# A change to a kernel

A Trainium2 kernel in raw Bass. Each change is traced through the code before it is run; then its result is given, and at the end why.

## The inputs

The reference program's inputs, by name, type and shape:

~~~text
x: float32 [8, 112, 256]
ctx_1024: float32 [8, 375, 256]
g_xattn: float32 [2]
g_ffn: float32 [2]
L0_xattn_Wq: float32 [256, 256]
L0_xattn_Wkv: float32 [256, 512]
L0_xattn_Wp: float32 [256, 256]
L0_xattn_bp: float32 [256]
L0_xattn_ln_g: float32 [16]
L0_xattn_ln_b: float32 [16]
L0_ffn_weight: float32 [256, 256]
L0_ffn_aux_weight1: float32 [256, 256]
L0_ffn_aux_weight2: float32 [256, 256]
L0_ffn_bias: float32 [256]
L1_xattn_Wq1: float32 [256, 512]
L1_xattn_Wk1: float32 [256, 512]
L1_xattn_Wv1: float32 [256, 512]
L1_xattn_Wk2: float32 [256, 512]
L1_xattn_Wv2: float32 [256, 512]
L1_xattn_Wo: float32 [512, 256]
L1_xattn_bo: float32 [256]
L1_ffn_gate_w: float32 [8, 256]
L1_ffn_gate_up_proj: float32 [8, 2048, 256]
L1_ffn_down_proj: float32 [8, 256, 1024]
~~~

## The kernel

This version passes the check below. Parts that the changes do not touch are left out, as marked.

~~~python
import numpy as np
import concourse.bass as bass
from concourse import mybir
from contextlib import ExitStack
F = mybir.dt.float32
FR = mybir.dt.float32r
I32 = mybir.dt.int32
U32 = mybir.dt.uint32
ALU = mybir.AluOpType
ACT = mybir.ActivationFunctionType
AX = mybir.AxisListType
NB, NQ, NC, D = 8, 112, 375, 256
H0, H1 = 16, 8
NT = NB * NQ
NE, NI = 8, 1024
KT1 = [(0, 112), (112, 125), (237, 125), (362, 125)]
KT0 = [(0, 125), (125, 125), (250, 125)]
EPS = 1e-5
class Queue:
    def __init__(self, sem):
        self.sem, self.n, self.items, self.guard = sem, 0, [], []
    def put(self, make, *waits):
        self.n += 1
        self.items.append((make, flat(waits), (self.sem, 1)))
        return (self.sem, self.n)
    def dma(self, count, make, *waits):
        count.n += 16
        self.items.append((make, flat(waits), (count.sem, 16)))
        return (count.sem, count.n)
    def control(self, make):
        self.items.append((make, None, None))
    def issue(self, eng):
        seen = [{}]
        for make, waits, inc in self.items:
            if waits is None:
                make(eng, seen)
                continue
            for sem, value in waits:
                if seen[-1].get(sem.name, 0) < value:
                    eng.wait_ge(sem, value)
                    seen[-1][sem.name] = value
            make(eng).then_inc(*inc)
def f_(ap):
    return ap.bitcast(F)
def matmul3(e, out, a, b, start, stop):
    (ah, al), (bh, bl) = a, b
    e.matmul(out, ah, bh, start=start, stop=False)
    e.matmul(out, ah, bl, start=False, stop=False)
    return e.matmul(out, al, bh, start=False, stop=stop)
class Count:
    def __init__(self, sem):
        self.sem, self.n = sem, 0
def flat(x):
    if x is None:
        return []
    if isinstance(x, list) or (isinstance(x, tuple) and not (len(x) == 2 and isinstance(x[1], int))):
        return [t for y in x for t in flat(y)]
    return [x]
class Ring:
    def __init__(self, slots):
        self.slots, self.idle, self.free = list(slots), list(range(len(slots))), [[] for _ in slots]
    def take(self):
        k = self.idle.pop(0)
        return self.slots[k], self.free[k], k
    def release(self, k, *tokens):
        self.free[k] = flat(tokens)
        self.idle.append(k)
def build(nc, A, out):
    ctx = ExitStack()
    with ctx:
        def sb(name, shape, dt=F):
            return ctx.enter_context(nc.sbuf_tensor(name, shape, dt))
        def sem(name):
            return ctx.enter_context(nc.semaphore(name))
        def overlay(size, *groups):
            made = {}
            for group in groups:
                with ExitStack() as own:
                    for name, n, dt in group:
                        made[name] = own.enter_context(nc.sbuf_tensor(name, [128, n], dt))
            sb(groups[0][0][0] + "_all", [128, size])
            return made
        pe, act, dve, pool, sp = (Queue(sem(n)) for n in ("s_pe", "s_act", "s_dve", "s_pool", "s_sp"))
        ps = ctx.enter_context(nc.psum_tensor("ps", [128, 8, 512], F))
        ident = sb("ident", [128, 128])
        X = sb("X", [NQ, NB, D])
        XN = sb("XN", [NQ, NB, D])
        st = sb("st", [NQ, NB, 6])
        mv = sb("mv", [NQ, NB, 2])
        ve = sb("ve", [NQ, NB])
        rstd = sb("rstd", [NQ, NB])
        mhalf = sb("mhalf", [128, 48])
# ... lines 93 to 95 left out
        B = overlay(30720,
# ... lines 97 to 104 left out
        def tile(name, *shape):
            a = B[name][0:shape[0], :]
            if len(shape) == 3:
                a = a.rearrange("p (a b) -> p a b", a=shape[1])
            if len(shape) == 4:
                a = a.rearrange("p (a b c) -> p a b c", a=shape[1], b=shape[2])
            return a
        CT, ZT = tile("CT", 128, 2, 3000), tile("ZT", 128, 1024)
        QM = [tile(f"QM{i}", 128, H0, NQ) for i in range(2)]
# ... lines 114 to 116 left out
        KK = [tile(f"KK{i}", 128, 8, 488) for i in range(2)]
        QL = [tile(f"QL{i}", 128, 2, 8, NQ) for i in range(2)]
        VV = [tile(f"VV{i}", 125, 4, 512) for i in range(2)]
        W1 = {n: tile(n, 128, 2, 512) for n in w1n}
        WO = tile("WO", 128, 4, 256)
        WR, WL = [B[f"WR{i}"] for i in range(3)], [B[f"WL{i}"] for i in range(3)]
        WH = [B[f"WH{i}"] for i in range(2)]
        WS, XGf = overlay(3584, [("WS", 3584, F)], [("XGf", 2048, FR)]).values()
        XTf, XTo = overlay(1792, [("XT", 1792, F)], [("XTo", 1536, FR)]).values()
        XT = XTf[:, :].rearrange("p (a b) -> p a b", a=2)
        def cols(o, a, b):
            return WS[:, o:o + a * b].rearrange("p (a b) -> p a b", a=a)
        Wq0, Wkv, Wp = cols(0, 2, 256), cols(512, 2, 512), cols(1536, 2, 256)
        FW = [cols(2048 + 512 * i, 2, 256) for i in range(3)]
        GW = sb("GW", [128, 2, NE])
# ... lines 132 to 134 left out
        PF = sb("P", [128, 1536])
        P = PF[0:NQ, :].rearrange("p (a b) -> p a b", a=3)
        PT = sb("PT", [128, 8, 448])
# ... lines 138 to 147 left out
        def load(q, make, *waits):
            nsem[0] += 1
            return q.dma(Count(sem(f"s_in{nsem[0]}")), make, *waits)
        l_x = load(sp, lambda e: e.dma_start(X[:, :, :], A["x"].rearrange("b p d -> p b d")))
        l_wq = load(sp, lambda e: e.dma_start(Wq0[:, :, :], A["L0_xattn_Wq"].rearrange("(k p) n -> p k n", p=128)))
# ... lines 153 to 170 left out
        xs = nc.dram_tensor("xs", [NE * NT, D], F).ap()
        ys = nc.dram_tensor("ys", [NE * NT, D], F).ap()
# ... lines 173 to 175 left out
        def zero_fill(*waits):
            for dst in (xs, ys):
                dz = dst.rearrange("(p r) d -> p (r d)", p=128)
                for i in range(14):
                    t = sp.dma(n_z, lambda e, i=i, dz=dz: e.dma_start(dz[:, i * 1024:(i + 1) * 1024], ZT), c_z, waits)
            zeroed.append(t)
# ... lines 182 to 187 left out
        c = dve.put(lambda e: e.tensor_copy(mk[:, 0:1], mi[:, 1:2]), c)
        c = dve.put(lambda e: e.tensor_scalar(mk[:, 1:2], mk[:, 0:1], 1.0 / 16, None, ALU.mult), c)
        c_mk = dve.put(lambda e: e.tensor_scalar(mk[:, 0:1], mk[:, 1:2], -1.0, 1.0, ALU.mult, ALU.add), c)
        c_tb = dve.put(lambda e: e.memset(ps[:, 2:4, :], 0.0))
        c_v1, c_kp = [], []
        for i in range(2):
            c = pool.put(lambda e, i=i: e.memset(V0[i], 0.0))
            v0h = V0[i].rearrange("p b (h d) -> p (b h) d", d=32)
            c_v1.append(pool.put(lambda e, v0h=v0h: e.memset(v0h[:, :, 16:17], 1.0), c))
            c_kp.append(dve.put(lambda e, i=i: e.tensor_copy(K0[i][:, :, 375:376], ZT[:, 0:8].unsqueeze(2)), c_z))
        c_tg = act.put(lambda e: e.activation(tg[:, :], gt[:, :], ACT.Tanh), l_gx, l_gf)
        c_g4 = dve.put(lambda e: e.tensor_scalar(G4, G, 4.0, None, ALU.mult), l_gb)
        c_b4 = dve.put(lambda e: e.tensor_scalar(B4, Bt, 4.0, None, ALU.mult), l_gb2)
        def center(W, load_tok):
            toks = []
            for k in range(2):
                w = W[:, k, 0:256].rearrange("p (h d) -> p h d", d=16)
                s, u = S2[:, 0:16], S2[:, 16:32]
                a = dve.put(lambda e, w=w, s=s: e.tensor_reduce(s, w, AX.X, ALU.add), load_tok, toks)
                b = dve.put(lambda e, s=s, u=u: e.tensor_scalar(u, s, 1.0 / 16, None, ALU.mult), a, toks)
                c = dve.put(lambda e, w=w, u=u: e.tensor_tensor(
                    w, w, u.unsqueeze(2).to_broadcast([128, 16, 16]), ALU.subtract), b)
                toks = [c]
            return toks
# ... lines 212 to 216 left out
        def later(fn):
            pending.append(fn)
        def run_pending():
            now, pending[:] = pending[:], []
            for fn in now:
                fn()
        def norm_stats(b, *waits):
            a = dve.put(lambda e: e.bn_stats(st[:, b, :], X[:, b, :]), waits)
            a = dve.put(lambda e: e.bn_aggr(mv[:, b, :], st[:, b, :]), a, waits)
            a = pool.put(lambda e: e.tensor_scalar(ve[:, b:b + 1], mv[:, b, 1:2], EPS, None, ALU.add), a)
            rsw[b] = pool.put(lambda e: e.tensor_tensor(rstd[:, b:b + 1], ve[:, b:b + 1], mhalf[0:NQ, 0:1], ALU.pow),
                              a, c_mh)
        def norm_apply(b):
            xnw[b] = dve.put(lambda e: e.tensor_scalar(XN[:, b, :], X[:, b, :], mv[:, b, 0:1], rstd[:, b:b + 1],
                                                       ALU.subtract, ALU.mult), rsw[b], xnr.get(b))
        def transposed(b):
            bk, fr, r = misc.take()
            for k in range(2):
                t = pe.put(lambda e, k=k: e.transpose(ps[:, bk, k * NQ:(k + 1) * NQ],
                                                      XN[:, b, k * 128:(k + 1) * 128], ident[0:NQ, 0:NQ]),
                           xnw[b], fr, c_id)
            xnr[b] = t
            def copied():
                c = act.put(lambda e: e.activation(XT[:, :, b * NQ:(b + 1) * NQ],
                                                   ps[:, bk, 0:2 * NQ].rearrange("p (k n) -> p k n", k=2), ACT.Copy),
                            t, xtr.get(b))
                misc.release(r, c)
                xtw[b] = c
            later(copied)
# ... lines 246 to 248 left out
        def head_norm(get, n, g, be_, store):
            st_ = {}
            def products():
                bk, r, t = get()
                k, kfr, rk = knq.take()
                i, fr, ri = sqq.take()
                def squares():
                    a = act.put(lambda e: e.activation(sq[0:n, i, :], ps[0:n, bk, 0:256], ACT.Square), t, fr)
                    c = act.put(lambda e: e.activation(kn[0:n, k, :], ps[0:n, bk, 0:256], ACT.Copy), t, kfr)
                    misc.release(r, a, c)
                    def stats():
                        b = dve.put(lambda e: e.tensor_reduce(
                            ss[0:n, i, :], sq[0:n, i, :].rearrange("p (h d) -> p h d", d=16), AX.X, ALU.add), a, fr)
                        d = pool.put(lambda e: e.tensor_scalar(sv[0:n, i, :], ss[0:n, i, :], 1.0 / 16, EPS,
                                                               ALU.mult, ALU.add), b, fr)
                        d = pool.put(lambda e: e.tensor_tensor(sr[0:n, i, :], sv[0:n, i, :], mhalf[0:n, 0:16],
                                                               ALU.pow), d, c_mh)
                        st_["sq"] = (i, ri, k, rk, b, c, d)
                    later(stats)
                later(squares)
            def scaled():
                i, ri, k, rk, b, c, d = st_["sq"]
                v = kn[0:n, k, :].rearrange("p (h d) -> p h d", d=16)
                a = dve.put(lambda e: e.tensor_tensor(
                    v, v, sr[0:n, i, :].unsqueeze(2).to_broadcast([n, 16, 16]), ALU.mult), c, d)
                sqq.release(ri, a, b)
                a = pool.put(lambda e: e.tensor_tensor(kn[0:n, k, :], kn[0:n, k, :], g[0:n, :], ALU.mult),
                             a, l_gb, c_g4)
                a = pool.put(lambda e: e.tensor_tensor(kn[0:n, k, :], kn[0:n, k, :], be_[0:n, :], ALU.add),
                             a, l_gb2, c_b4)
                st_["kn"] = (k, rk, a)
            def parts():
                k, rk, a = st_["kn"]
                s, hfr, rs = hlq.take()
                x = kn[0:n, k, :].rearrange("p (g d) -> p g d", d=32).unsqueeze(2).to_broadcast([n, 8, 2, 32])
                if g is G:
                    o = KHL[0:n, s, :, :].rearrange("p g (r v d) -> p g r v d", r=2, v=2)
                    hi, lo = o[:, :, :, 0, :], o[:, :, :, 1, :]
                else:
                    o = KHL[0:n, s, :, :].rearrange("p g (v r d) -> p g v r d", r=2, v=2)
                    hi, lo = o[:, :, 0, :, :], o[:, :, 1, :, :]
                a = act.put(lambda e: e.activation(hi.bitcast(FR), x, ACT.Copy), a, hfr)
                def low():
                    c = dve.put(lambda e: e.tensor_tensor(lo, x, hi, ALU.subtract), a, hfr)
                    knq.release(rk, a, c)
                    store([a, c], s, rs)
                later(lambda: later(low))
            return products, scaled, parts
        events = {}
        def at(step, fn):
            events.setdefault(step, []).append(fn)
        def kv_plan(b):
            buf = b % 2
            qk[b], vv[b] = [], []
            lct = l_ct[0 if b < 1 else 1]
            hl = {}
            def key_products(j):
                off = b * NC + j * 125
                bk, fr, r = misc.take()
                for k in range(2):
                    t = pe.put(lambda e, k=k: e.matmul(ps[0:125, bk, 0:256], CT[:, k, off:off + 125],
                                                       Wkv[:, k, 0:256], start=(k == 0), stop=(k == 1)),
                               lct, w_kv, fr)
                return bk, r, t
            def query_products():
                bk, fr, r = misc.take()
                for k in range(2):
                    t = pe.put(lambda e, k=k: e.matmul(ps[0:NQ, bk, 0:256], XT[:, k, b * NQ:(b + 1) * NQ],
                                                       Wq0[:, k, :], start=(k == 0), stop=(k == 1)),
                               xtw[b], w_q, fr)
                xtr[b] = t
                return bk, r, t
            def values(j):
                off = b * NC + j * 125
                bk, fr, r = misc.take()
                for k in range(2):
                    t = pe.put(lambda e, k=k: e.matmul(ps[0:125, bk, 0:256], CT[:, k, off:off + 125],
                                                       Wkv[:, k, 256:512], start=(k == 0), stop=(k == 1)),
                               lct, w_kv, fr)
                def copied():
                    v = act.put(lambda e: e.activation(
                        V0[buf][:, j, :].rearrange("p (h d) -> p h d", d=32)[:, :, 0:16],
                        ps[0:125, bk, 0:256].rearrange("p (h d) -> p h d", d=16), ACT.Copy),
                        t, c_v1, vfree[b - 2] if b > 1 else None)
                    misc.release(r, v)
                    vv[b].append(v)
                later(copied)
            def spread(j, c):
                tok, s, rs = hl[j]
                m = NQ if j is None else 125
                bk, fr, r = misc.take()
                for g in range(4):
                    t = pe.put(lambda e, g=g: e.transpose(ps[:, bk, g * m:(g + 1) * m], KHL[0:m, s, 4 * c + g, :],
                                                          ident[0:m, 0:m]), tok, fr)
                if c:
                    hlq.release(rs, t)
                src = ps[:, bk, 0:4 * m].rearrange("p (g n) -> p g n", g=4)
                free_ = sfree.get(b - 2)
                def copied():
                    if j is None:
                        qv = QM[buf].rearrange("p (g w) n -> p g w n", w=2)
                        w = [act.put(lambda e: e.activation(qv[:, 4 * c:4 * c + 4, 0, :], src, ACT.Copy,
                                                            scale=mk[:, 0:1]), t, c_mk, free_)]
                        def second():
                            w.append(dve.put(lambda e: e.tensor_scalar(
                                qv[:, 4 * c:4 * c + 4, 1, :], src, mk[:, 1:2], None, ALU.mult), t, c_mk, w, free_))
                            misc.release(r, w)
                            qk[b].extend(w)
                        later(second)
                        return
                    o = K0[buf][:, 4 * c:4 * c + 4, j * 125:(j + 1) * 125]
                    if c == 0:
                        w = act.put(lambda e: e.activation(o, src, ACT.Copy), t, free_)
                    else:
                        w = dve.put(lambda e: e.tensor_copy(o, src), t, free_)
                    misc.release(r, w)
                    qk[b].append(w)
                later(copied)
            base = H0 * (b - 1)
            for j, when in ((0, -8), (1, -4), (None, 0), (2, 4)):
                get = query_products if j is None else (lambda j=j: key_products(j))
                n, g, be_ = (NQ, G4, B4) if j is None else (125, G, Bt)
                steps = head_norm(get, n, g, be_, lambda tok, s, rs, j=j: hl.update({j: (tok, s, rs)}))
                for fn, d in zip(steps, (0, 5, 7)):
                    at(base + when + d, fn)
                for c in range(2):
                    at(base + when + 10 + c, lambda j=j, c=c: spread(j, c))
            at(base - 4, lambda: norm_stats(b, l_x))
            at(base - 3, lambda: norm_apply(b))
            at(base - 2, lambda: transposed(b))
            for j, when in enumerate((5, 8, 13)):
                at(base + when, lambda j=j: values(j))
        def kv1_gen(b, over):
            n, buf = NB + b, b % 2
            kf = [sfree[n - 2], over]
            qk[n], vv[n] = [], []
            xb = XT[:, :, b * NQ:(b + 1) * NQ]
            if b < 2:
                qk[n].append(dve.put(lambda e: e.tensor_copy(KK[buf][:, :, 487:488], mhalf[:, 0:8].unsqueeze(2)),
                                     kf, c_mh))
            for f in range(4):
                bk, fr, r = misc.take()
                for k in range(2):
                    t = pe.put(lambda e, k=k, f=f, bk=bk: e.matmul(
                        ps[:, bk, NQ:487], W1["Wk2"][:, k, f * 128:(f + 1) * 128], CT[:, k, b * NC:(b + 1) * NC],
                        start=(k == 0), stop=(k == 1)), fr, l_w1["Wk2"], l_ct)
                for k in range(2):
                    t = pe.put(lambda e, k=k, f=f, bk=bk: e.matmul(
                        ps[:, bk, 0:NQ], W1["Wk1"][:, k, f * 128:(f + 1) * 128], xb[:, k, :],
                        start=(k == 0), stop=(k == 1)), fr, l_w1["Wk1"], xtw[b])
                def copied(f=f, bk=bk, r=r, t=t):
                    half_ = [(slice(64 * i, 64 * i + 64), slice(64 - 64 * i, 128 - 64 * i)) for i in range(2)]
                    a = [act.put(lambda e, i=i, hi=hi: e.activation(
                        KK[buf][hi, 2 * f + i, 0:487], ps[hi, bk, 0:487], ACT.Copy), t, kf)
                        for i, (hi, lo) in enumerate(half_)]
                    c = [dve.put(lambda e, i=i, hi=hi, lo=lo: e.tensor_tensor(
                        KK[buf][lo, 2 * f + i, 0:487], ps[hi, bk, 0:487], f_(KK[buf][hi, 2 * f + i, 0:487]),
                        ALU.subtract), a[i], kf) for i, (hi, lo) in enumerate(half_)]
                    qk[n].extend(a + c)
                    misc.release(r, c)
# ... lines 409 to 411 left out
            for f in range(4):
                for k in range(2):
                    t = pe.put(lambda e, k=k, f=f, bk=bk: e.matmul(
                        ps[:, bk, f * NQ:(f + 1) * NQ], W1["Wq1"][:, k, f * 128:(f + 1) * 128], xb[:, k, :],
                        start=(k == 0), stop=(k == 1)), fr, l_w1["Wq1"], xtw[b])
            qf = [kf, vfree[n - 2]] if b == 0 else kf
            def q_copied(bk=bk, r=r, t=t):
                for i in range(2):
# ... lines 420 to 432 left out
            yield
            vf = [vfree[n - 2], over, zeroed]
            for j in range(4):
                bk, fr, r = misc.take()
                rows = NQ if j == 0 else 125
                for k in range(2):
                    if j == 0:
# ... lines 440 to 442 left out
                        xtr[b] = t
                    else:
                        off = b * NC + (j - 1) * 125
                        t = pe.put(lambda e, k=k, bk=bk, off=off: e.matmul(
                            ps[0:125, bk, :], CT[:, k, off:off + 125], W1["Wv2"][:, k, :],
                            start=(k == 0), stop=(k == 1)), fr, l_w1["Wv2"], l_ct)
                def v_copied(j=j, bk=bk, r=r, t=t, rows=rows):
                    c = act.put(lambda e: e.activation(VV[buf][0:rows, j, :], ps[0:rows, bk, :], ACT.Copy), t, vf)
                    misc.release(r, c)
                    vv[n].append(c)
                later(v_copied)
                yield
        SR, TR = Ring([0, 1]), Ring([2, 3])
        PR, PTR = Ring([0, 1, 2]), Ring(range(8))
        MR = Ring([0, 1, 2])
# ... lines 458 to 460 left out
        HA = S2[:, 2048:2496].rearrange("p (i c n) -> p i c n", i=2, c=2)
        HB = S2[:, 2496:2944].rearrange("p (i c n) -> p i c n", i=2, c=2)
        def shape_of(n):
            return (0, n, H0, KT0, 4, NC) if n < NB else (1, n - NB, H1, KT1, 2, NQ + NC)
        def stage_s(n, h):
            layer, b, heads, kts, group, nk = shape_of(n)
            buf = b % 2
            bk, fr, r = SR.take()
            if layer == 0:
                t = pe.put(lambda e: e.matmul(ps[0:NQ, bk, 0:376], QM[buf][:, h, :], K0[buf][:, h // 2, :],
                                              start=True, stop=True), fr, qk[n], c_kp)
            else:
                for v in range(2):
                    t = pe.put(lambda e, v=v: e.matmul(ps[0:NQ, bk, 0:488], QL[buf][:, v, h, :], KK[buf][:, h, :],
# ... lines 475 to 481 left out
            if layer == 0:
                a = act.put(lambda e: e.activation(P[:, p, 0:nk], ps[0:NQ, bk, 0:nk], ACT.Exp,
                                                   bias=nm[:, m:m + 1]), a, pfr)
            else:
                a = act.put(lambda e: e.activation(P[:, p, 0:nk], ps[0:NQ, bk, 0:nk], ACT.Exp,
                                                   bias=nm[:, m:m + 1], accum_out=rsum[:, buf, h:h + 1]),
# ... lines 488 to 491 left out
        def stage_t(n, h):
            layer, _, _, kts = shape_of(n)[:4]
            a, p, pr = info[("p", n, h)]
            bk, fr, r = TR.take()
            for j, (o, w) in enumerate(kts):
                t = pe.put(lambda e, j=j, o=o, w=w: e.transpose(
                    ps[0:w, bk, j * NQ:(j + 1) * NQ], P[:, p, o:o + w], ident[0:NQ, 0:NQ]), a, fr, c_tb)
# ... lines 499 to 501 left out
            if h % 2 == 0 or (layer == 0 and h % 4 != 1):
                c = act.put(lambda e: e.activation(PT[0:125, s, 0:w], ps[0:125, bk, 0:w], ACT.Copy), t, pfr)
            else:
                c = dve.put(lambda e: e.tensor_copy(PT[0:125, s, 0:w], ps[0:125, bk, 0:w]), t, pfr)
            TR.release(r, c)
            info[("t", n, h)] = (c, s, sr_)
        def stage_v(n, h0):
            layer, b, heads, kts, group, nk = shape_of(n)
            buf = b % 2
            if layer == 0:
                for j, (o, w) in enumerate(kts):
                    for i in range(group):
                        h = h0 + i
                        c, s, sr_ = info[("t", n, h)]
                        t = pe.put(lambda e, j=j, i=i, s=s, h=h: e.matmul(
                            ps[32 * i:32 * i + 32, 4, (h // 4) * NQ:(h // 4) * NQ + NQ],
                            V0[buf][:, j, h * 32:h * 32 + 32], PT[0:125, s, j * NQ:(j + 1) * NQ],
                            start=(j == 0), stop=(j == 2), tile_position=(0, 32 * i)), c, obfree[0], vv[n])
            else:
                for i in range(group):
                    h = h0 + i
                    c, s, sr_ = info[("t", n, h)]
                    for j, (o, w) in enumerate(kts):
                        t = pe.put(lambda e, j=j, s=s, h=h, w=w: e.matmul(
                            ps[0:NQ, 4, h * 64:(h + 1) * 64], PT[0:w, s, j * NQ:(j + 1) * NQ],
# ... lines 527 to 530 left out
            if h0 + group == heads:
                vfree[n] = t
                return tail_gen(n, t)
            return None
        def residual(b, bk, bi, gi, t, r, tanh=False):
            i = b % 2
# ... lines 537 to 539 left out
            def added(a=a):
                a = dve.put(lambda e: e.scalar_tensor_tensor(X[:, b, :], tt[:, i, :], tg[0:NQ, gi:gi + 1],
                                                             X[:, b, :], ALU.mult, ALU.add), a, c_tg, xnw[b])
                ttf[i] = a
                norm_stats(b, a)
            def tanhed():
                c = act.put(lambda e: e.activation(tt[:, i, :], tt[:, i, :], ACT.Tanh), a)
                later(lambda: added(c))
            if tanh:
                later(tanhed)
            else:
                added()
        def tail_gen(n, t):
# ... lines 553 to 599 left out
            yield
            for _ in range(2 if layer == 0 else 0):
                yield
            norm_apply(b)
            yield
            transposed(b)
# ... lines 606 to 613 left out
            for stage, dst, free_ in ((0, HA[:, i], haf), (1, HB[:, i], hbf)):
# ... lines 615 to 624 left out
                if stage == 0:
                    xtr[b] = t
                else:
                    haf[i] = t
                cur, src = c, dst
# ... lines 630 to 639 left out
            yield
            for _ in range(2 if layer == 0 else 0):
                yield
            norm_apply(b)
            yield
            transposed(b)
        R = {n: sb("r_" + n, [NQ, NB, NE]) for n in ("p", "e1", "o1", "e2", "o2", "p2", "m", "t", "u")}
        r1 = {n: sb("q_" + n, [NQ, NB]) for n in ("mx", "z", "v1", "v2", "a", "b", "w1", "w2", "s1", "s2", "d")}
        i1, i2 = sb("i1", [NQ, NB], U32), sb("i2", [NQ, NB], U32)
        cnt = sb("cnt", [NQ, NE], I32)
        dec = sb("dec", [NQ, NE])
        ebase = sb("ebase", [NQ, NE])
        base_ = sb("base", [NQ, 2, NE])
        ebi = sb("ebi", [NQ, 2, NE], I32)
        tri, ones = sq[0:NQ, 0, 0:NQ], sq[0:NQ, 1, 0:NQ]
        n_sc = Count(sem("s_scatter"))
        con, base_tok, scattered, w_toks = {}, [None], [None], []
        V = lambda f, *w: dve.put(f, *w)
        def router_constants():
            c1 = pool.put(lambda e: e.iota(ebi[:, 0, :], pattern=[[NT, NE]], base=0, channel_multiplier=0))
            c2 = pool.put(lambda e: e.iota(ebi[:, 1, :], pattern=[[-1, NE]], base=NE, channel_multiplier=0))
            c1 = pool.put(lambda e: e.tensor_copy(ebase[:, :], ebi[:, 0, :]), c1)
            con["dec"] = pool.put(lambda e: e.tensor_copy(dec[:, :], ebi[:, 1, :]), c2)
            base_tok[0] = pool.put(lambda e: e.tensor_copy(base_[:, 0, :], ebase[:, :]), c1)
            con["ones"] = c3 = pool.put(lambda e: e.memset(ones[:, :], 1.0), qk[NB - 1])
            con["tri"] = pool.put(lambda e: e.affine_select(out=tri[:, :], in_=ones[:, :], compare_op=ALU.is_ge,
                                                            fill=0.0, base=-1, pattern=[[1, NQ]],
                                                            channel_multiplier=-1), c3)
        def route(b):
# ... lines 669 to 675 left out
            a = V(lambda e: e.tensor_reduce(q["mx"], ps[0:NQ, bk, 0:8], AX.X, ALU.max), t)
            a = V(lambda e: e.tensor_scalar(r["t"], ps[0:NQ, bk, 0:8], q["mx"], None, ALU.subtract), a)
            misc.release(rr, a)
            a = act.put(lambda e: e.activation(r["u"], r["t"], ACT.Exp), a)
            yield
            a = V(lambda e: e.tensor_reduce(q["z"], r["u"], AX.X, ALU.add), a)
            a = V(lambda e: e.reciprocal(q["d"], q["z"]), a)
            a = V(lambda e: e.tensor_scalar(r["p"], r["u"], q["d"], None, ALU.mult), a)
            def first_of(src, v, eq, mx, oh, a):
                a = V(lambda e: e.tensor_reduce(v, src, AX.X, ALU.max), a)
                a = V(lambda e: e.scalar_tensor_tensor(eq, src, v, dec[:, :], ALU.is_equal, ALU.mult), a, con["dec"])
                a = V(lambda e: e.tensor_reduce(mx, eq, AX.X, ALU.max), a)
                return V(lambda e: e.tensor_scalar(oh, eq, mx, None, ALU.is_equal), a)
            a = first_of(r["p"], q["v1"], r["e1"], q["a"], r["o1"], a)
            a = V(lambda e: e.scalar_tensor_tensor(r["p2"], r["o1"], -2.0, r["p"], ALU.mult, ALU.add), a)
# ... lines 691 to 716 left out
            for i_, tok in zip((i1, i2), slots):
                scattered[0] = pool.dma(n_sc, lambda e, i_=i_: e.indirect_dma_start(
                    xs, bass.IndirectOffsetOnAxis(ap=i_[:, b:b + 1], axis=0), XN[:, b, :], None),
                    tok, xnw[b], zeroed)
        lag_t, lag_v = 2, 4
        items = [(n, h) for n in range(2 * NB) for h in range(shape_of(n)[2])]
        first = {n: items.index((n, 0)) for n in range(2 * NB)}
        for b in range(NB):
            kv_plan(b)
        at(first[1] + 1, lambda: zero_fill(qk[1]))
        for b in range(NB):
            g, base = [None], first[NB + b - 1]
            def begin(b=b, g=g):
                g[0] = kv1_gen(b, qk[NB - 1] if b < 2 else [])
            def more(g=g):
                next(g[0], None)
            whens = (0, 2, 4, 5, 7, 9, 10, 12, 14) if b == 0 else (0, 1, 2, 3, 4, 4, 5, 6, 7)
            at(base + whens[0], begin)
            for w in whens:
                at(base + w, more)
        at(first[NB] + 1, router_constants)
        pre_free = []
        at(first[2 * NB - 1], lambda: pre_free.append((pe.sem, pe.n)))
        tails = []
        for s in range(min(events), len(items) + lag_v + 1):
# ... lines 742 to 746 left out
            if 0 <= s - lag_v < len(items):
                n2, h2 = items[s - lag_v]
                group = shape_of(n2)[4]
                if h2 % group == group - 1:
                    g = stage_v(n2, h2 - group + 1)
                    if g is not None:
                        next(g)
                        tails.append(g)
            for g in list(tails):
                if next(g, 0) == 0:
                    tails.remove(g)
            for fn in events.get(s, ()):
                fn()
        big_free = [vfree[2 * NB - 1]]
        wfree_ = {i: pre_free if i < 5 else big_free for i in range(6)}
        while tails or pending:
            run_pending()
            for g in list(tails):
                if next(g, 0) == 0:
                    tails.remove(g)
        big_free = [(pe.sem, pe.n)]
        wfree_[5] = big_free
        xt3 = list(xtw.values())
        ln3 = list(xnw.values())
        w_sem = [Count(sem(f"s_wg{i}")) for i in range(9)]
        wraw, wl = {}, {}
        wread = {}
        def load_expert(e_):
            i = e_ % 3
            for c, (o, n, src) in enumerate(((0, 2048, A["gupT"][e_, :, 0:2048]), (2048, 2048, A["gupT"][e_, :, 2048:4096]),
                                             (4096, 2048, A["dwnT"][e_]))):
                wraw[(e_, c)] = sp.dma(w_sem[3 * i + c], lambda e, o=o, n=n, src=src: e.dma_start(WR[i][:, o:o + n], src),
                                       wfree_[min(3 * e_ + c, 5)] if e_ < 2 else big_free, wread.get(e_ - 3))
        def split_piece(e_, c, first_=False):
            cs = slice(c * 1024, (c + 1) * 1024)
            w, l, h = WR[e_ % 3][:, cs], WL[e_ % 3][:, cs], WH[e_ % 2][:, cs]
            a = act.put(lambda e: e.activation(h, w, ACT.Copy), wraw[(e_, c // 2)], wread.get(e_ - 2))
            q = pool if c % 2 and not first_ else dve
            b = q.put(lambda e: e.tensor_tensor(l, w, f_(h), ALU.subtract), a)
            wl.setdefault(e_, {})[c] = b
        load_expert(0)
        load_expert(1)
        load_expert(2)
        n_tok = V(lambda e: e.tensor_tensor(cnt[:, :], base_[:, 0, :], ebase[:, :], ALU.subtract), base_tok[0])
        sct = scattered[0]
        n_xg = [Count(sem(f"s_xg{i}")) for i in range(5)]
        n_y = [Count(sem(f"s_y{i}")) for i in range(4)]
        begun = [(dve.sem, dve.n), (act.sem, act.n)]
        PTf = PT[:, :, :].rearrange("p a b -> p (a b)")
        HS = PTf[:, 0:1024]
        SG, H32 = (PTf[:, o:o + 1024].rearrange("p (a b) -> p a b", a=2) for o in (1024, 2048))
        HT = HTf[:, 0:3072].rearrange("p (j v n) -> p j v n", j=3, v=2)
        HTo = (HTf[:, 3072:4096], XTo[:, 0:1024])
        XGT = XGf[:, :].rearrange("p (j v n) -> p j v n", j=2, v=2)
        XGTo = XTo[:, 1024:1536].rearrange("p (v n) -> p v n", v=2)
        YS = cols(2048, 4, 256)
        XG = PF[:, 0:1280].rearrange("p (a b) -> p a b", a=5)
        pairs, slots_h = Ring([(0, 1), (2, 3), (4, 7)]), Ring([0, 1, 2])
        halves = Ring([0, 1])
        ybank = [list(begun), list(begun)]
        for ring in (pairs, slots_h, halves):
            ring.free = [list(begun) for _ in ring.free]
        xgfree, xtf, ysf, tl, unit = {}, {}, {}, {}, {}
        def tile_load(row, xi):
            return sp.dma(n_xg[xi], lambda e: e.dma_start(XG[:, xi, :], xs[row:row + 128, :]),
                          sct, xgfree.get(xi), big_free)
        def load_pair(e_):
            tl[e_] = [tile_load(e_ * NT + t_ * 128, 2 * (e_ % 2) + t_) for t_ in range(2)]
        def x_in(e_):
            j = e_ % 2
            (bk, _), fr, r = pairs.take()
            for t_ in range(2):
                for k in range(2):
                    t = pe.put(lambda e, k=k, t_=t_: e.transpose(
                        ps[:, bk, k * 256 + t_ * 128:k * 256 + t_ * 128 + 128],
                        XG[:, 2 * j + t_, k * 128:(k + 1) * 128], ident[:, :]), tl[e_], fr)
                xgfree[2 * j + t_] = t
            a = act.put(lambda e: e.activation(XGT[:, j, 0, :], ps[:, bk, :], ACT.Copy), t, xtf.get(j), begun)
            c = dve.put(lambda e: e.tensor_tensor(XGT[:, j, 1, :], ps[:, bk, :], f_(XGT[:, j, 0, :]), ALU.subtract),
                        a, xtf.get(j))
            pairs.release(r, c)
            tl[("x", e_)] = [a, c]
        def up(e_, dc):
            j = e_ % 2
            banks, fr, r = pairs.take()
            for part_ in range(2):
                for c2 in range(2):
                    for k in range(2):
                        o = k * 2048 + part_ * 1024 + (2 * dc + c2) * 128
                        t = pe.put(lambda e, k=k, o=o, part_=part_, c2=c2: matmul3(
                            e, ps[:, banks[part_], c2 * 256:(c2 + 1) * 256],
                            [WH[e_ % 2][:, o:o + 128], WL[e_ % 3][:, o:o + 128]],
                            [XGT[:, j, v, k * 256:(k + 1) * 256] for v in range(2)], k == 0, k == 1),
                            tl[("x", e_)], fr, wl[e_][o // 1024])
                if part_ == 0:
                    tgate = t
            if dc == 3:
                xtf[j] = t
            i, hfr, rh = halves.take()
            s_ = act.put(lambda e: e.activation(SG[:, i, :], ps[:, banks[0], :], ACT.Silu), tgate, hfr)
            m = dve.put(lambda e: e.tensor_tensor(H32[:, i, :], SG[:, i, :], ps[:, banks[1], :], ALU.mult),
                        s_, t, hfr)
            pairs.release(r, s_, m)
            unit[(e_, dc)] = (i, rh, m)
        def up_split(e_, dc):
            i, rh, m = unit[(e_, dc)]
            s_, fr, r = slots_h.take()
            a = act.put(lambda e: e.activation(HT[:, s_, 0, :], H32[:, i, :], ACT.Copy), m, fr)
            c = dve.put(lambda e: e.tensor_tensor(HT[:, s_, 1, :], H32[:, i, :], f_(HT[:, s_, 0, :]), ALU.subtract),
                        a, fr)
            halves.release(rh, a, c)
            unit[(e_, dc)] = (s_, r, [a, c])
        def down(e_, dc):
            s_, r, toks = unit[(e_, dc)]
            last = []
            for t_ in range(2):
                for c2 in range(2):
                    o, w = c2 * 256 + t_ * 128, 4096 + (2 * dc + c2) * 256
                    t = pe.put(lambda e, t_=t_, c2=c2, o=o, w=w: matmul3(
                        e, ps[:, 5 + t_, 0:256], [HT[:, s_, v, o:o + 128] for v in range(2)],
                        [WH[e_ % 2][:, w:w + 256], WL[e_ % 3][:, w:w + 256]],
                        dc == 0 and c2 == 0, dc == 3 and c2 == 1), toks, ybank[t_], wl[e_][4 + dc // 2])
                last.append(t)
            slots_h.release(r, t)
            if dc == 3:
                for t_ in range(2):
                    y_out(last[t_], 5 + t_, 2 * (e_ % 2) + t_, e_ * NT + t_ * 128)
        def y_out(t, bk, i, row):
            if i % 2:
                c = act.put(lambda e: e.activation(YS[:, i, :], ps[:, bk, 0:256], ACT.Copy), t, ysf.get(i))
            else:
                c = dve.put(lambda e: e.tensor_copy(YS[:, i, :], ps[:, bk, 0:256]), t, ysf.get(i))
            ybank[bk - 5] = [c]
            ysf[i] = sp.dma(n_y[i], lambda e: e.dma_start(ys[row:row + 128, :], YS[:, i, :]), c)
        def extra_tile(e_, t_):
            row = e_ * NT + t_ * 128
            l = tile_load(row, 4)
            for k in range(2):
                t = pe.put(lambda e, k=k: e.transpose(ps[:, 5, k * 128:(k + 1) * 128],
                                                      XG[:, 4, k * 128:(k + 1) * 128], ident[:, :]), l, ybank[0],
                           (act.sem, act.n), (dve.sem, dve.n))
            xgfree[4] = t
            a = act.put(lambda e: e.activation(XGTo[:, 0, :], ps[:, 5, 0:256], ACT.Copy), t)
            c = dve.put(lambda e: e.tensor_tensor(XGTo[:, 1, :], ps[:, 5, 0:256], f_(XGTo[:, 0, :]), ALU.subtract), a)
            hs = []
            for q in range(2):
                for part_ in range(2):
                    bk = 2 * q + part_
                    for k in range(2):
                        o = k * 2048 + part_ * 1024 + q * 512
                        t = pe.put(lambda e, k=k, o=o, bk=bk: matmul3(
                            e, ps[:, bk, :], [XGTo[:, v, k * 128:(k + 1) * 128] for v in range(2)],
                            [WH[e_ % 2][:, o:o + 512], WL[e_ % 3][:, o:o + 512]], k == 0, k == 1), c, a)
                s_ = act.put(lambda e, q=q: e.activation(SG[:, q, :], ps[:, 2 * q, :], ACT.Silu), t)
                hs.append(dve.put(lambda e, q=q: e.tensor_tensor(
                    HS[:, q * 512:(q + 1) * 512], SG[:, q, :], ps[:, 2 * q + 1, :], ALU.mult), s_, t))
            cs = []
            for q, bk in ((0, 4), (1, 7)):
                for k in range(4):
                    kk = 4 * q + k
                    t = pe.put(lambda e, kk=kk, k=k, bk=bk: e.transpose(
                        ps[:, bk, k * 128:(k + 1) * 128], HS[:, kk * 128:(kk + 1) * 128], ident[:, :]), hs[q])
                o = slice(q * 512, (q + 1) * 512)
                a = act.put(lambda e, o=o, bk=bk: e.activation(HTo[0][:, o], ps[:, bk, :], ACT.Copy), t)
                c = dve.put(lambda e, o=o, bk=bk: e.tensor_tensor(HTo[1][:, o], ps[:, bk, :], f_(HTo[0][:, o]),
                                                                  ALU.subtract), a)
                cs.append([a, c])
            for k in range(8):
                t = pe.put(lambda e, k=k: matmul3(
                    e, ps[:, 6, 0:256], [HTo[v][:, k * 128:(k + 1) * 128] for v in range(2)],
                    [WH[e_ % 2][:, 4096 + k * 256:4352 + k * 256], WL[e_ % 3][:, 4096 + k * 256:4352 + k * 256]],
                    k == 0, k == 7), cs[k // 4], ybank[1])
            y_out(t, 6, 2 * (e_ % 2) + 1, row)
        engines = (pe, act, dve, sp)
        def skip_unless(count_above, e_, body):
            counts = [c for c in n_xg + n_y]
            before = [(q, q.n) for q in engines] + [(c, c.n) for c in counts]
            for q in engines:
                def begin(eng, seen, q=q):
                    if seen[-1].get(n_tok[0].name, 0) < n_tok[1]:
                        eng.wait_ge(*n_tok)
                        seen[-1][n_tok[0].name] = n_tok[1]
                    v = eng.value_load(cnt[0:1, e_:e_ + 1], min_val=0, max_val=NT)
                    g = ExitStack()
                    g.enter_context(eng.If(v > count_above))
                    q.guard.append(g)
                    seen.append(dict(seen[-1]))
# ... lines 934 to 936 left out
            for q in engines:
                own = [(q, dict_n(before, q), q.n)]
                if q is sp:
                    own += [d for d in delta if d[0] in counts]
                def end(eng, seen, q=q, own=own):
                    q.guard.pop().close()
                    seen.pop()
                    with eng.Else():
                        for c, a_, b_ in own:
                            if b_ > a_:
                                eng.wait_ge(c.sem, a_)
                                eng.sem_inc(c.sem, b_ - a_)
                q.control(end)
        def dict_n(before, q):
            return [n for c, n in before if c is q][0]
        def overflow(e_, t_):
            def body():
                extra_tile(e_, t_)
                if t_ < 6:
                    overflow(e_, t_ + 1)
            skip_unless(128 * t_, e_, body)
        def all_over():
            toks = [(q.sem, q.n) for q in (pe, act, dve)]
            for ring in (pairs, slots_h, halves):
                for f in ring.free:
                    f += toks
            for k in (0, 1):
                ybank[k] = ybank[k] + toks
        load_pair(0)
        load_pair(1)
        for c in range(6):
            split_piece(0, c, True)
        x_in(0)
        units = [(e_, dc) for e_ in range(NE) for dc in range(4)]
        for i in range(len(units) + 2):
            if i < len(units):
                e_, dc = units[i]
                up(e_, dc)
                if dc == 2 and e_ + 1 < NE:
                    x_in(e_ + 1)
                    if e_ + 2 < NE:
                        load_pair(e_ + 2)
            if 1 <= i <= len(units):
                up_split(*units[i - 1])
            if i >= 2:
                p_, pdc = units[i - 2]
                down(p_, pdc)
                if pdc == 3:
                    overflow(p_, 2)
                    all_over()
                    wread[p_] = (pe.sem, pe.n)
                    if p_ + 3 < NE:
                        load_expert(p_ + 3)
            if i < len(units) and dc >= 1 and e_ + 1 < NE:
                split_piece(e_ + 1, 2 * dc - 2)
                split_piece(e_ + 1, 2 * dc - 1)
        ylast = list(ysf.values())
        n_g = [Count(sem(f"s_g{i}")) for i in range(4)]
        n_o = Count(sem("s_out"))
        yfree = {}
        ot = None
        Y2 = XT.rearrange('p a b -> p (a b)')[:, 0:1024].rearrange('p (a b) -> p a b', a=4)
        OUT = X
        for b in range(NB):
            g = []
            for c_, i_ in enumerate((i1, i2)):
                s_ = (2 * b + c_) % 4
                g.append(pool.dma(n_g[s_], lambda e, b=b, s_=s_, i_=i_: e.indirect_dma_start(
                    Y2[0:NQ, s_, :], None, ys, bass.IndirectOffsetOnAxis(ap=i_[:, b:b + 1], axis=0)),
                    ylast, yfree.get(s_)))
            s0, s1 = (2 * b) % 4, (2 * b + 1) % 4
            i = b % 2
            a = V(lambda e, b=b, i=i, s0=s0: e.tensor_scalar(tt[:, i, :], Y2[0:NQ, s0, :], r1["w1"][:, b:b + 1], None,
                                                             ALU.mult), g[0], w_toks, yfree.get("t%d" % i),
                  ttf[i])
            a = V(lambda e, b=b, i=i, s1=s1: e.scalar_tensor_tensor(
                tt[:, i, :], Y2[0:NQ, s1, :], r1["w2"][:, b:b + 1], tt[:, i, :], ALU.mult, ALU.add), a, g[1])
            yfree[s0] = yfree[s1] = a
# ... lines 1015 to 1021 left out
        block.sync(lambda e: sp.issue(e))
        block.gpsimd(lambda e: pool.issue(e))
        block.scalar(lambda e: act.issue(e))
        block.vector(lambda e: dve.issue(e))
        block.tensor(lambda e: pe.issue(e))
def kernel(**inputs):
    import concourse.bacc as _bacc
    from concourse.bass_utils import run_bass_kernel_spmd as _run
    a = {k: np.asarray(v) for k, v in inputs.items()}
    host = {n: a[n] for n in a if n not in ("ctx_1024", "L0_xattn_ln_g", "L0_xattn_ln_b", "L1_ffn_gate_w",
                                            "L1_ffn_gate_up_proj", "L1_ffn_down_proj")}
    host["ctxT"] = a["ctx_1024"].reshape(NB * NC, D).T
    host["lng16"] = np.tile(a["L0_xattn_ln_g"], 16)
    host["lnb16"] = np.tile(a["L0_xattn_ln_b"], 16)
    host["gate_wT"] = a["L1_ffn_gate_w"].T
    host["gupT"] = a["L1_ffn_gate_up_proj"].reshape(NE, 2 * NI, 2, 128).transpose(0, 3, 2, 1).reshape(NE, 128, 4096)
    host["dwnT"] = a["L1_ffn_down_proj"].reshape(NE, D, 8, 128).transpose(0, 3, 2, 1).reshape(NE, 128, 2048)
    nc = _bacc.Bacc("TRN2", target_bir_lowering=False, num_devices=1)
    arrays, args = {}, {}
    for name, v in host.items():
        v = np.ascontiguousarray(v)
        arrays[f"in_{name}"] = v
        args[name] = nc.dram_tensor(f"in_{name}", v.shape, mybir.dt.from_np(v.dtype), kind="ExternalInput").ap()
    out = nc.dram_tensor("out_0", (NB, NQ, D), F, kind="ExternalOutput").ap()
# ... lines 1046 to 1049 left out
~~~

## The check

Each version is built for the chip and then run in the instruction-level simulator with its race detector on. The run must end, and the outputs must be finite and agree with the reference within bounds. A version can fail by a data race, a semaphore race, a deadlock, NaN or inf, wrong values, a read of memory that it has not written, or a refusal by the build. The simulator fills memory that was never written with NaN and refuses most reads of bytes that still belong to an earlier tile.

## Change 1, to the kernel above

~~~diff
--- before.py
+++ after.py
@@ -365,7 +365,7 @@
                     qk[b].append(w)
                 later(copied)
             base = H0 * (b - 1)
-            for j, when in ((0, -8), (1, -4), (None, 0), (2, 4)):
+            for j, when in ((0, -9), (1, -5), (None, -1), (2, 3)):
                 get = query_products if j is None else (lambda j=j: key_products(j))
                 n, g, be_ = (NQ, G4, B4) if j is None else (125, G, Bt)
                 steps = head_norm(get, n, g, be_, lambda tok, s, rs, j=j: hl.update({j: (tok, s, rs)}))
@@ -373,10 +373,10 @@
                     at(base + when + d, fn)
                 for c in range(2):
                     at(base + when + 10 + c, lambda j=j, c=c: spread(j, c))
-            at(base - 4, lambda: norm_stats(b, l_x))
-            at(base - 3, lambda: norm_apply(b))
-            at(base - 2, lambda: transposed(b))
-            for j, when in enumerate((5, 8, 13)):
+            at(base - 6, lambda: norm_stats(b, l_x))
+            at(base - 4, lambda: norm_apply(b))
+            at(base - 3, lambda: transposed(b))
+            for j, when in enumerate((4,7,12)):
                 at(base + when, lambda j=j: values(j))
         def kv1_gen(b, over):
             n, buf = NB + b, b % 2
@@ -771,10 +771,12 @@
         w_sem = [Count(sem(f"s_wg{i}")) for i in range(9)]
         wraw, wl = {}, {}
         wread = {}
-        def load_expert(e_):
+        def load_expert(e_, chunks=(0, 1, 2)):
             i = e_ % 3
             for c, (o, n, src) in enumerate(((0, 2048, A["gupT"][e_, :, 0:2048]), (2048, 2048, A["gupT"][e_, :, 2048:4096]),
                                              (4096, 2048, A["dwnT"][e_]))):
+                if c not in chunks:
+                    continue
                 wraw[(e_, c)] = sp.dma(w_sem[3 * i + c], lambda e, o=o, n=n, src=src: e.dma_start(WR[i][:, o:o + n], src),
                                        wfree_[min(3 * e_ + c, 5)] if e_ < 2 else big_free, wread.get(e_ - 3))
         def split_piece(e_, c, first_=False):
@@ -785,8 +787,7 @@
             b = q.put(lambda e: e.tensor_tensor(l, w, f_(h), ALU.subtract), a)
             wl.setdefault(e_, {})[c] = b
         load_expert(0)
-        load_expert(1)
-        load_expert(2)
+        load_expert(1, (0, 1))
         n_tok = V(lambda e: e.tensor_tensor(cnt[:, :], base_[:, 0, :], ebase[:, :], ALU.subtract), base_tok[0])
         sct = scattered[0]
         n_xg = [Count(sem(f"s_xg{i}")) for i in range(5)]
@@ -812,6 +813,8 @@
                           sct, xgfree.get(xi), big_free)
         def load_pair(e_):
             tl[e_] = [tile_load(e_ * NT + t_ * 128, 2 * (e_ % 2) + t_) for t_ in range(2)]
+        def load_ahead(e_):
+            tl[("over", e_)] = xgfree[4] = tile_load(e_ * NT + 256, 4)
         def x_in(e_):
             j = e_ % 2
             (bk, _), fr, r = pairs.take()
@@ -880,12 +883,12 @@
             ysf[i] = sp.dma(n_y[i], lambda e: e.dma_start(ys[row:row + 128, :], YS[:, i, :]), c)
         def extra_tile(e_, t_):
             row = e_ * NT + t_ * 128
-            l = tile_load(row, 4)
+            l = tl[("over", e_)] if t_ == 2 else tile_load(row, 4)
             for k in range(2):
                 t = pe.put(lambda e, k=k: e.transpose(ps[:, 5, k * 128:(k + 1) * 128],
                                                       XG[:, 4, k * 128:(k + 1) * 128], ident[:, :]), l, ybank[0],
                            (act.sem, act.n), (dve.sem, dve.n))
-            xgfree[4] = t
+            xgfree[4] = [t, l]
             a = act.put(lambda e: e.activation(XGTo[:, 0, :], ps[:, 5, 0:256], ACT.Copy), t)
             c = dve.put(lambda e: e.tensor_tensor(XGTo[:, 1, :], ps[:, 5, 0:256], f_(XGTo[:, 0, :]), ALU.subtract), a)
             hs = []
@@ -962,8 +965,12 @@
                     f += toks
             for k in (0, 1):
                 ybank[k] = ybank[k] + toks
+        act.put(lambda e: e.activation(ve[:, 0:1], mhalf[0:NQ, 0:1], ACT.Silu), (pool.sem, pool.n))
         load_pair(0)
+        load_ahead(0)
         load_pair(1)
+        load_expert(1, (2,))
+        load_expert(2)
         for c in range(6):
             split_piece(0, c, True)
         x_in(0)
@@ -984,6 +991,8 @@
                 if pdc == 3:
                     overflow(p_, 2)
                     all_over()
+                    if p_ + 1 < NE:
+                        load_ahead(p_ + 1)
                     wread[p_] = (pe.sem, pe.n)
                     if p_ + 3 < NE:
                         load_expert(p_ + 3)
~~~

### Trace

1. Hunks in order.
- kv_plan, head steps: start offsets (0,-8),(1,-4),(None,0),(2,4) become -9,-5,-1,3. Touches `misc` banks, the `knq`/`sqq`/`hlq` rings, K0 and QM.
- kv_plan, norms and values: norm_stats moves from base-4 to base-6, norm_apply from -3 to -4, transposed from -2 to -3, values from 5,8,13 to 4,7,12. Touches st, mv, ve, rstd, XN, XT, V0.
- load_expert gains `chunks`; expert 1 chunk 2 and all of expert 2 are loaded after the first row tiles. Touches WR and w_sem.
- `load_ahead` loads XG slot 4 on n_xg[4] outside the conditional.
- extra_tile takes that token for t_ == 2, and `xgfree[4] = [t, l]`.
- A Silu activation writes `ve[:, 0:1]` on the ACT queue.
- load_ahead(0) at the start, and load_ahead(p_+1) after each overflow.

2. Do the moved kv steps still find what they read at build time? `base = H0 * (b - 1)` gives 16(b-1), so b=0 has base -16, b=1 has 0, b=7 has 96. For b=1: norm_stats at -6, norm_apply at -4, transposed at -3. `rsw[b]` is set inside norm_stats at once. `xtw[b]` is set in `copied`, deferred through `later`. query_products reads it at -1, two steps after transposed, the same gap as before. The call of run_pending inside the main loop is left out; the gap is what counts, and it did not change. b=0 runs the same with -22, -20, -19, -17, and the loop starts at `min(events)`, now -25.

3. Inside head_norm the offsets (0,5,7), +10 and +11 are untouched. `st_["sq"]` is stored two deferrals after products and read at +5. `hl[j]` is stored two deferrals after parts (+7), so by +9, and read at +10. Unchanged relations.

4. Could an earlier spread read `sfree.get(b - 2)` before it exists, and so drop a wait on K0 or QM? The last score stage of batch b-2 is item 16(b-2)+15, which is base-1. The first spread is now -9+10 = base+1. If stage_s runs at its own item's step (those loop lines are left out, but `s - lag_v` for stage_v suggests it), the token exists two steps earlier. Middle trip b=4: base 48, stage_s of batch 2 ends at 47, spread at 49. Last trip b=7: 95 against 97. Holds.

5. `vfree[b - 2]` would be a KeyError if late. stage_v closes batch b-2 at step 16(b-2)+15+4 = base+3, before that step's events. values(0) is at base+4 and its `copied` runs later still. For b=2: base 16, vfree[0] set at 19, values at 20. One step of margin remains, and it suffices.

6. Other readers of finished lists: the last spread is j=2 at base+14, copied one step on at base+15, while scores of b begin at base+16. `zero_fill(qk[1])` at 17 and `qk[NB-1]` at 112 now see complete lists with more margin than before.

7. Ring exhaustion: `self.idle.pop(0)` fails at build if the ring is empty. `knq`, `sqq` and `hlq` are taken, in the printed code, only from steps that all shift by one, so their occupancy is the old one moved. `misc` is also taken in tail_gen, whose lines are left out, as is the ring's size. Takes per step modulo 16 after the change: 1,2,5,6,9,10,14 a spread; 3,11,15 products; 4,12 values; 7 products and values; 13 spread and transposed. Before, the same pattern stood one later, so kv against kv is identical. Against a tail starting at residue 3, the doubles now fall on 7 and 13 instead of 8 and 14, and the query spreads hold a bank for two steps at 9 to 11. Whether a tail takes two banks there cannot be read; left as residual risk.

8. Does any queue order turn into a cycle? Outside the conditionals every wait names a token already put, since `put` returns the count when it appends. Each queue follows append order, so edges point backwards only. No cycle from reordered puts.

9. load_expert: `wraw[(1, 2)]` is needed by split_piece(1, 4), called in the unit loop; load_expert(1, (2,)) precedes it. Index min(3+2,5)=5 gives wfree_[5], the rebound big_free, as before. Chunks 0 and 1 take indices 3 and 4, pre_free. Each of the nine w_sem gets one load first. load_pair(0) now stands ahead on sp and waits `sct`; the scatters wait on tokens of routing and zeroing, none of which needs these weights. Closed.

10. load_ahead and XG. PF columns 1024:1280 are slot 4, formerly part of P. The wait big_free = (pe.sem, pe.n), taken after the tails, covers the PE transposes that read P; extra_tile wrote that slot under the same wait. Rows: e_*896+256 to +384, for e_=7 ending at 6656 of 7168, in bounds; xs is zeroed by 14 pieces of 1024 columns (14336 = 56 rows × 256 per partition), and the scatter waits `zeroed`. So unrouted rows are zeros, not NaN.

11. n_xg[4] counting. load_ahead(0) brings it to 16. skip_unless(256) records before=16; nested tile_loads t_=3..6 add 64, to 80. Not taken: sp's Else does `wait_ge(c.sem, 16)` and then `sem_inc` 64, so the increment comes after the DMA has fully landed. Then load_ahead(1) waits `xgfree[4] = [t, l]`, l at 80, and brings 96. Taken at t_=2 only: the Else at level 3 waits 16 and adds 64. All taken: t_=3 waits [t, 16] before issuing, and so on. Since l is in the wait list, sp itself observes each completion before the next DMA shares the semaphore, which answers the Trainium skill's DMA page on two in-flight DMAs filling one count.

12. Does PE in expert 1 wait on the right thing? Its token is (n_xg[4], 96), reachable only after the 80 and the new 16. In a skipped expert PE never waits l, but it does not read slot 4 either. t, the PE count, is supplied by PE's own Else. WAR on slot 4: load_ahead(p+1) waits t of t_=6, whose count lies past every transpose of slot 4 in that overflow. Last: p_=6 loads for 7; p_=7 is guarded by `p_ + 1 < NE`, and the Else or the body waits the final load.

13. Position on sp: load_ahead after overflow(p) blocks sp until PE passes t. PE's overflow work needs sp loads that stand before it, so nothing waits in a circle. The delta lines in skip_unless are left out; load_ahead lies outside every body, so it changes only the start values.

14. The added ACT write to `ve`: earlier accessors are pool's tensor_scalar and pow in norm_stats. `(pool.sem, pool.n)` counts every pool compute instruction so far, so both are complete for all b. No printed later line reads ve. mhalf is read; its writer's line is left out, but pool's pow waits `c_mh`, so waiting for pool covers it. Shapes [112,1] both, SBUF, Silu of the constant is finite. ACT neighbours: the tail's activations before, split_piece's Copy after, on other buffers. `begun` was taken earlier and later tokens use the new count.

15. Weighing: the riskiest new access is the unconditional DMA into slot 4 sharing n_xg[4] with conditional loads; `xgfree[4] = [t, l]` with the Else's wait closes it. What remains is `misc` occupancy against unseen tail lines, which would stop the build. The forecast is that the version passes.

Verdict before the run: it passes the check (chance of passing: 82 in 100).

### Result

The version passed the check.

## Why change 1 passed

A near version failed with a data race:

~~~text
RaceCondition: Single-core race (core 0)
WRITE(P) without proper synchronization with prior op WRITE(P) that updates s_xg4 to 16, but this WRITE only waited on s_xg4 >= 0. Both are SDMA packets (numbered per (queue, engine) ring, over the whole run, in the order their producers registered them): prior is packets on HWDGE queue of SP (qSPDynamicHW) engines 0,1,2,3,4,5,6,7,8,9,10,11,12,13,14,15 (#57 on engine 0); current is packets on HWDGE queue of SP (qSPDynamicHW) engines 0,1,2,3,4,5,6,7,8,9,10,11,12,13,14,15 (#58 on engine 0): same ring (engine 0), but no packet from #57 up to (not including) #58 carries DMB or WB, and a bit on the [cut]
[cut]
~~~

From that version to this one:

~~~diff
--- before.py
+++ after.py
@@ -814,4 +814,6 @@
         def load_pair(e_):
             tl[e_] = [tile_load(e_ * NT + t_ * 128, 2 * (e_ % 2) + t_) for t_ in range(2)]
+        def load_ahead(e_):
+            tl[("over", e_)] = xgfree[4] = tile_load(e_ * NT + 256, 4)
         def x_in(e_):
             j = e_ % 2
@@ -828,5 +830,4 @@
             pairs.release(r, c)
             tl[("x", e_)] = [a, c]
-            tl[("over", e_)] = tile_load(e_ * NT + 256, 4)
         def up(e_, dc):
             j = e_ % 2
@@ -888,5 +889,5 @@
                                                       XG[:, 4, k * 128:(k + 1) * 128], ident[:, :]), l, ybank[0],
                            (act.sem, act.n), (dve.sem, dve.n))
-            xgfree[4] = t
+            xgfree[4] = [t, l]
             a = act.put(lambda e: e.activation(XGTo[:, 0, :], ps[:, 5, 0:256], ACT.Copy), t)
             c = dve.put(lambda e: e.tensor_tensor(XGTo[:, 1, :], ps[:, 5, 0:256], f_(XGTo[:, 0, :]), ALU.subtract), a)
@@ -967,4 +968,5 @@
         act.put(lambda e: e.activation(ve[:, 0:1], mhalf[0:NQ, 0:1], ACT.Silu), (pool.sem, pool.n))
         load_pair(0)
+        load_ahead(0)
         load_pair(1)
         load_expert(1, (2,))
@@ -990,4 +992,6 @@
                     overflow(p_, 2)
                     all_over()
+                    if p_ + 1 < NE:
+                        load_ahead(p_ + 1)
                     wread[p_] = (pe.sem, pe.n)
                     if p_ + 3 < NE:
~~~

The riskiest access is the unconditional load into row-tile slot 4 (`XG[:, 4, :]`, inside `P`), which shares `n_xg[4]` with the conditional loads. In the near version that load sat in `x_in`. `x_in(0)` issues the first one, raising s_xg4 to 16. `x_in(1)` runs at unit i=2, while `overflow(0)` is traced only at i=5. So `xgfree.get(4)` is still None, and the second `tile_load` waits only `sct` and `big_free`. The message says this: a WRITE(P) whose prior sets s_xg4 to 16 "only waited on s_xg4 >= 0".

The message refuses this although both are on one ring. The Trainium skill's DMA page agrees: DMAs on one queue are not ordered in their writes, and only the completion semaphore orders them. Expert 0's unread tile would also be overwritten.

Here `load_ahead(p_ + 1)` stands after `overflow(p_, 2)`, and `load_ahead` stores its token in `xgfree[4]`. `xgfree[4] = [t, l]` then makes each next load wait for the previous load and for its PE transposes. With all overflow skipped, the printed Else does `eng.wait_ge(c.sem, a_)` at 16 and adds 64, giving the 80 that expert 1's load awaits. The delta lines feeding it are left out. The near run shows the missing wait on the earlier load; dropping `l` alone was not run.

On a chip. No chip run of this version is shown, and a pass in the simulator leaves that open.

The trace in hindsight. The forecast was right. Steps 11 and 12 decided it: the count goes 16, 80, 96, and each next load into slot 4 waits `[t, l]`. Steps 4, 7, 11 and 13 rest partly on left-out lines (main-loop order, the `misc` size and tail takes, and the delta list); step 7 says its bank count cannot be read. The pass settles that doubt for the build: no ring ran empty. It also shows that the `vfree` entry of step 5 was there in time at build, though not by how many steps, and it bears out in the simulator the Else arithmetic of step 11.

To carry over. When a conditional DMA load is hoisted to run ahead into a single slot, check that at the point in build order where the next load is put, the slot's free token already names the previous load and its readers, on the taken and the skipped path alike.
